# A change to a kernel

A Trainium2 kernel in raw Bass. Each change is traced through the code before it is run; then its result is given, and at the end why.

## The inputs

From the reference program:

~~~python
kernel_name = 'mk_gnn_resnorm_d2_gnn_r8_ac1039'
_drawn_inputs = setup_inputs
def setup_inputs(seed: int=0):
    np.random.seed(seed)
    _w = jnp.asarray
    def _rec_inputs():
        import jax
        import jax.numpy as jnp
        _gk = jax.random.key(seed)
        x = -0.0009044 + 1 * jax.random.normal(jax.random.fold_in(_gk, 1), (12500, 32), jnp.float32)
        src = jax.random.randint(jax.random.fold_in(_gk, 2), (400000,), 0, 12500, jnp.int32)
        dst = jax.random.randint(jax.random.fold_in(_gk, 3), (400000,), 0, 12500, jnp.int32)
        _o = jnp.argsort(dst, stable=True)
        src = src[_o]
        dst = dst[_o]
        edge_attr_32 = -9.77346e-05 + 0.999888 * jax.random.normal(jax.random.fold_in(_gk, 12), (400000, 32), jnp.float32)
        return (x, src, dst, edge_attr_32)
    x, src, dst, edge_attr_32 = _rec_inputs()
    def _L0_gnn_setup():
        import jax, jax.numpy as jnp
        import numpy as np
        N_NODES = 6250
        N_EDGES = 200000
        D_FEAT = 32
        key = jax.random.key(seed)
        k1, k2, k3, k4 = jax.random.split(key, 4)
        node_feat = jax.random.normal(k1, (N_NODES, D_FEAT), dtype=jnp.float32)
        edge_feat = jax.random.normal(k2, (N_EDGES, D_FEAT), dtype=jnp.float32)
        eps = jnp.zeros((1,), dtype=jnp.float32)
        src = jax.random.randint(k3, (N_EDGES,), 0, N_NODES, dtype=jnp.int64)
        dst = jax.random.randint(k4, (N_EDGES,), 0, N_NODES, dtype=jnp.int64)
        return {'node_feat': node_feat, 'edge_feat': edge_feat, 'eps': eps, 'src': src, 'dst': dst}
    _L0_gnn_all = _L0_gnn_setup()
    _L0_gnn_in = {k: v for k, v in _L0_gnn_all.items() if k in ('eps',)}
    del _L0_gnn_all
    def _L1_gnn_setup():
        import jax, jax.numpy as jnp
        import numpy as np
        N_NODES = 12500
        key = jax.random.key(seed)
        k1, k2, k3 = jax.random.split(key, 3)
        node_f = jax.random.normal(k1, (N_NODES, 32), dtype=jnp.float32)
        src = jax.random.randint(k2, (200000,), 0, N_NODES, dtype=jnp.int64)
        dst = jax.random.randint(k3, (200000,), 0, N_NODES, dtype=jnp.int64)
        return {'node_f': node_f, 'src': src, 'dst': dst}
    _L1_gnn_all = _L1_gnn_setup()
    _L1_gnn_in = {k: v for k, v in _L1_gnn_all.items() if k in ()}
    del _L1_gnn_all
    return {'x': x, 'src': src, 'dst': dst, 'edge_attr_32': edge_attr_32, 'L0_gnn_eps': _L0_gnn_in['eps']}
def setup_inputs(seed=0):
    import zlib
    import numpy as np
    out = dict(_drawn_inputs(seed))
    spreads = {}
    factors = {}
    for name, (base, spread) in spreads.items():
        noise = np.random.default_rng([zlib.crc32(name.encode()), seed]).standard_normal(out[name].shape)
        drawn = base * np.exp(spread * noise) if base else spread * noise
        out[name] = jnp.asarray(drawn.astype(out[name].dtype))
    for name, factor in factors.items():
        out[name] = (out[name] * factor).astype(out[name].dtype)
    return out
~~~

## The kernel

This version passes the check below. Parts that the changes do not touch are left out, as marked.

~~~python
import concourse.bass as bass
from concourse import mybir
from contextlib import ExitStack
F32, BF16, F16, I32, U32 = mybir.dt.float32, mybir.dt.bfloat16, mybir.dt.float16, mybir.dt.int32, mybir.dt.uint32
ALU = mybir.AluOpType
ACT = mybir.ActivationFunctionType
AX = mybir.AxisListType
P = 128
PARTS = 3
SPAN = 5
LN_EPS = 1e-5
ROUND = 12582912.0
def build(nc, x, src, dst, edge, eps, out, table, x1):
    N, D = x.shape
    E = src.shape[0]
    J = 25
    GE = P * J
    G = E // GE
    W = P
    X = 32
    L = X - 1
    WD = 108
    Y = 512 - WD
    YQ = Y // 4
    C = -(-N // P)
    DE = D + 1
    D3 = PARTS * D
    TAIL = N - (P - 1) * C
    JA = 13
    R = X + D3
    BANDS = [(0, P - 16), (P - 16, P - 1)]
    NC = G
    TP = 100
    JT = GE // TP
    KEYS = C * SPAN
    CH = 8
    CC, CS = C // 2, CH * SPAN
    HB = JT // CH - 1
    BT, LT = HB * CH, CH
    BP, CP, LP = BT // 2, CH // 2, LT // 2
    HT = [JT // 2, JT - JT // 2]
    HS = [n * SPAN for n in HT]
# ... lines 43 to 47 left out
    stash = [nc.dram_tensor(f"stash{k}", ((NC + 1) // 2, P, HB, 2, CC * CS), BF16, kind="Internal").ap() for k in range(2)]
    degree_d = nc.dram_tensor("degree_d", (L * Y,), F32, kind="Internal").ap()
    with ExitStack() as ctx:
        def allocators(stack):
            return (lambda name, shape, dt=F32: stack.enter_context(nc.sbuf_tensor(name, shape, dt)),
                    lambda name: stack.enter_context(nc.psum_tensor(name, [P, 512], F32)))
        sb, pb = allocators(ctx)
        def sem(name):
            return ctx.enter_context(nc.semaphore(name))
# ... lines 57 to 60 left out
        low = sb("low", [P, 2])
        ident = sb("ident", [P, P])
        fold = sb("fold", [D3, D])
        fold_r = sb("fold_r", [R, DE])
        ones = sb("ones", [P, 1])
        ones_row = sb("ones_row", [1, P])
        iota_bank = pb("iota_ps")
        row_words = iota_bank[:, 0:KEYS // 2]
        iota_ps = row_words.bitcast(F16)
        eps_t = sb("eps_t", [P, 1])
        ln_eps = sb("ln_eps", [P, 1])
        A1 = 64
        acc_all = sb("acc", [A1 + D, P * C + W])
        acc, acc_1 = acc_all[0:DE, :], acc_all[A1:A1 + D, :]
        r_out = sb("r_out", [P, C])
        r_in = sb("r_in", [P, C])
# ... lines 77 to 97 left out
            def __init__(self, s):
                self.s, self.n = s, 0
            def __call__(self, ins):
                ins.then_inc(self.s, 1)
                self.n += 1
                return self.n
        V, A, PE = Tally(s_v), Tally(s_a), Tally(s_pe)
        def last_dim(ap, n):
            return ap.unsqueeze(2).to_broadcast([ap.shape[0], ap.shape[1], n])
        def tiles_of(ap, n):
            return ap.unsqueeze(1).to_broadcast([ap.shape[0], n, ap.shape[1]])
# ... lines 109 to 119 left out
        def load_edges(sp, g, edge_d, s):
            e0 = g * GE
            sp.dma_start(edge_d.rearrange("p j d -> p (j d)"),
                         edge[bass.ds(e0, GE), :].rearrange("(p j) d -> p (j d)", p=P)).then_inc(s, 16)
# ... lines 124 to 136 left out
        with nc.Block() as block:
            @block.gpsimd
            def _(gp):
                gp.iota(iota_i, [[1, P]], base=0, channel_multiplier=0).then_inc(s_const, 1)
                gp.iota(col_i[:, :], [[0, 1]], base=0, channel_multiplier=1).then_inc(s_const, 1)
                gp.iota(keys_i, [[1, KEYS]], base=0, channel_multiplier=0).then_inc(s_const, 1)
            @block.vector
            def _(ve):
                V(ve.memset(ones[:, :], 1.0))
                n = V(ve.memset(fold_r[:, :], 0.0))
                ve.wait_ge(s_v, n)
                V(ve.memset(fold_r[0:1, D:DE], 1.0))
                V(ve.memset(ones_row[:, :], 1.0))
                V(ve.memset(ln_eps[:, :], LN_EPS))
                ve.wait_ge(s_const, 3)
                V(ve.tensor_copy(iota[:, :], iota_i))
                n = V(ve.tensor_copy(key_16, keys_i))
                ve.wait_ge(s_v, n)
                V(ve.tensor_copy(row_words, key_16.bitcast(F32)))
                V(ve.tensor_copy(col[:, :], col_i[:, :]))
                for q, m in enumerate((D, SPAN)):
                    n = V(ve.tensor_scalar(high[:, q:q + 1], col_i[:, :], 0.5 - m / 2, 1.0 / m, ALU.add, ALU.mult))
                ve.wait_ge(s_v, n)
                n = V(ve.tensor_scalar(high[:, :], high[:, :], ROUND, ROUND, ALU.add, ALU.subtract))
                V(ve.tensor_scalar(ident[:, :], iota[:, :], col[:, 0:1], None, ALU.is_equal))
                ve.wait_ge(s_v, n)
                for q, m in enumerate((D, SPAN)):
                    n = V(ve.scalar_tensor_tensor(low[:, q:q + 1], high[:, q:q + 1], -float(m), col[:, :], ALU.mult, ALU.add))
                ve.wait_ge(s_v, n)
                V(ve.tensor_scalar(fold[:, :], iota[0:D3, 0:D], low[0:D3, 0:1], None, ALU.is_equal))
                n = V(ve.tensor_scalar(fold_r[:, 0:D], iota[:, 0:D], low[:, 0:1], None, ALU.is_equal))
                ve.wait_ge(s_v, n)
                V(ve.memset(fold_r[0:X, 0:D], 0.0))
        n_const = V.n
        def load_counts(sp, slot, use, h):
            sp.dma_start(counts[:, slot, 0:HB, h * CC:(h + 1) * CC, :].rearrange("p q c d -> p q (c d)"),
                         stash[slot][bass.ds(use, 1), :, :, h, :].squeeze(0)).then_inc(l_load[slot][h], 16)
        def layer_0():
# ... lines 175 to 183 left out
            def builds(g):
                return not isinstance(g, int) or g < G
            def sends(g):
                return not isinstance(g, int) or 1 <= g <= G
            def adds(g):
                return not isinstance(g, int) or 2 <= g
            def loads(slot, u):
                return u + 1 if slot else u
# ... lines 192 to 196 left out
            with ExitStack() as own:
# ... lines 198 to 226 left out
                agg, agg_degree = agg_bank[:, 0:WD], agg_bank[0:X, WD:WD + Y]
                folded = fold_bank[0:DE, 0:WD]
                taken = sb("taken", [R, WD])
                sum_ps = pb("sum_ps")[:, 0:JA * D].rearrange("p (j d) -> p j d", d=D)
                built = [own.enter_context(nc.psum_tensor(f"built{k}", [P, 2, 512], F32)) for k in range(2)]
# ... lines 232 to 255 left out
                IN = 64
                TB = 512 // NC
                ROUNDS = [(what, t, min(TB, JT - t)) for what in range(2) for t in range(0, JT, TB)]
                HALVES = [(0, JA), (JA, J)]
                def prepare_dve(ve):
                    def after(ins):
                        ve.wait_ge(s_v, V(ins))
# ... lines 263 to 294 left out
                def prepare_pe(te):
                    te.wait_ge(s_v, n_first)
                    PE(te.transpose(misc[0:JT, 0:NC], c_first[:, :], ident[0:NC, 0:NC]))
                    te.wait_ge(s_v, n_keys)
                    for k, (what, t, m) in enumerate(ROUNDS):
                        if k >= 2:
                            te.wait_ge(s_a, k - 1)
                        for q in range(m):
                            turned = (c_hi, c_key)[what][:, t + q, :]
                            last = te.transpose(turn[k % 2][0:TP, q * NC:(q + 1) * NC], turned, ident[0:NC, 0:NC])
                        PE(last)
                    te.wait_ge(s_v, n_base)
                    PE(te.matmul(spread[:, 0:G], ones_row[:, :], first[0:1, :], start=True, stop=True))
                    te.wait_ge(s_v, n_bad)
                    for h in range(2):
                        te.matmul(misc[0:HS[h], h * NC:(h + 1) * NC], pick[:, h, 0:HS[h]], first[:, :], start=True, stop=True)
                    PE(te.matmul(misc[0:1, 2 * NC:2 * NC + 1], bad[:, :], ones[0:NC, :], start=True, stop=True))
                def part(n, h):
                    j0, j1 = HALVES[h]
                    return msg[:, j0:j1, X + n * D:X + (n + 1) * D]
                def half(h):
                    return sum_ps[:, 0:HALVES[h][1] - HALVES[h][0], :]
                with nc.Block() as block:
# ... lines 318 to 322 left out
                        def tables(g, k):
                            ve.tensor_copy(hk_g[:, k, :, :, :], hk_all[:, :, 0:BT, bass.ds(g, 1)].to_broadcast([TP, 2, BT, 2])).then_inc(z_keys, 1)
                            ve.wait_ge(z_keys, g + 1)
# ... lines 326 to 340 left out
                            def left(h):
                                ve.wait_ge(z_part0[h], g)
                                ve.scalar_tensor_tensor(half(h), half(h), 0.0, part(0, h), ALU.max, ALU.subtract).then_inc(z_left[h], 1)
                            def last_part(h):
                                ve.wait_ge(z_part1[h], g)
                                ve.tensor_tensor(part(2, h), half(h), part(1, h), ALU.subtract).then_inc(z_part2[h], 1)
# ... lines 347 to 354 left out
                            def dst_hot(h):
                                j0, j1 = HALVES[h]
                                one_hot(ve, hot[:, j0:j1, 0:WD], rel[:, j0:j1, :], iota_ps)
                            def hi_hot(h):
                                j0, j1 = HALVES[h]
                                one_hot(ve, hot[:, j0:j1, WD:WD + Y], s_hi[:, j0:j1, :], iota_ps)
# ... lines 361 to 398 left out
                                if sends(g):
                                    left(0)
                                    indices()
                                if adds(g):
                                    sums_out()
                                if builds(g):
                                    chunk(g, k, 2)
                                if sends(g):
                                    last_part(0)
                                    ve.wait_ge(z_idx[3], g)
                                    dst_hot(0)
                                    add(1)
                                    hi_hot(0)
                                    left(1)
                                    lo_hot(0).then_inc(z_hot, 1)
                                    hi_hot(1)
                                    lo_hot(1)
                                    dst_hot(1)
                                    last_part(1)
                            if adds(g):
                                base = ve.value_load(first_i[0:1, bass.ds(g - 2, 1)], min_val=0, max_val=N - 1)
                                ve.wait_ge(z_folded, g - 1)
                                window = acc[:, bass.ds(base, WD)]
                                ve.tensor_tensor(window, window, folded, ALU.add)
                                ve.tensor_reduce(counted[D:DE, bass.ds(g - 2, 1)], folded[D:DE, :], AX.X, ALU.add).then_inc(z_acc, 1)
                            if not isinstance(g, int) or g + 1 < G:
                                tables(g + 1, 1 - k)
                                chunk(g + 1, 1 - k, 0)
                        turns(ve, step)
                        ve.wait_ge(z_acc, G)
                        n = V(ve.tensor_reduce(count[D:DE, :], counted[D:DE, :], AX.X, ALU.add))
                        ve.wait_ge(s_v, n)
                        V(ve.tensor_scalar(lost[D:DE, :], count[D:DE, :], float(E), None, ALU.not_equal))
                    @block.sync
                    def _(sp):
                        def load_ids(g, slot, n, s):
                            for p0, p1 in [(0, P - 1), (P - 1, P)]:
                                for ids, ids_d in ((src, src_t), (dst, dst_t)):
                                    sp.dma_start(ids_d[p0:p1, slot:slot + n, :],
                                                 ids[bass.ds(g * GE, n * GE)].rearrange("(k p j) -> p k j", k=n, j=J)[p0:p1]).then_inc(s, 16)
                        def load_edge(g, slot, n, s_e):
                            sp.dma_start(edge_t[:, slot:slot + n, :, :].rearrange("p k j d -> p k (j d)"),
                                         edge[bass.ds(g * GE, n * GE), :].rearrange("(k p j) d -> p k (j d)", k=n, j=J)).then_inc(s_e, 16)
                        load_ids(0, 0, 1, z_in0)
                        sp.dma_start(c_dst.rearrange("g j p -> g (j p)"), dst.rearrange("(g e) -> g e", e=GE)).then_inc(s_prep[0], 16)
                        sp.dma_start(c_src.rearrange("g j p -> g (j p)"), src.rearrange("(g e) -> g e", e=GE)).then_inc(s_prep[1], 16)
                        load_ids(1, 1, 1, z_in[0])
                        load_edge(0, 0, 1, z_edge0)
                        load_edge(1, 1, 1, z_edge[0])
                        load_ids(2, 2, 2, z_in[1])
                        load_edge(2, 2, 2, z_edge[1])
                        sp.dma_start(eps_t[:, :], eps.unsqueeze(0).to_broadcast([P, 1])).then_inc(s_x, 16)
                        def step(g, slot, u):
                            if slot % 2 == 0 and (not isinstance(g, int) or 2 <= g < G - 2):
                                sp.wait_ge(z_copy[1], g)
                                sp.sem_inc(s_mark, 1)
                                sp.wait_ge(z_idx[3], g)
                                n = 1 if isinstance(g, int) and g + 3 == G else 2
                                load_ids(g + 2, (slot + 2) % 4, n, z_in[1 - slot // 2])
                                load_edge(g + 2, (slot + 2) % 4, n, z_edge[1 - slot // 2])
                            if builds(g):
                                sp.wait_ge(z_counts[BP - 1], g + 1)
                                sp.dma_start(stash[slot % 2][bass.ds(u * 2 + slot // 2, 1), :, :, :, :].squeeze(0).rearrange("p q h x -> p (q h x)"),
                                             stage[:, slot % 2, :, :, :].rearrange("p q c d -> p (q c d)")).then_inc(z_stash[slot % 2], 16)
                        turns(sp, step)
                        for k in range(2):
                            sp.wait_ge(z_stash[k], (NC + 1 - k) // 2 * 16)
                        sp.wait_ge(z_clear, 1)
                        for p0, p1 in BANDS:
                            sp.dma_start(x_0[p0:p1, :, :].rearrange("p c d -> p (c d)"),
                                         x[p0 * C:p1 * C, :].rearrange("(p c) d -> p (c d)", c=C)).then_inc(s_x, 16)
                        sp.dma_start(x_0[P - 1:P, 0:TAIL, :].rearrange("p c d -> p (c d)"),
                                     x[(P - 1) * C:N, :].rearrange("(p c) d -> p (c d)", p=1)).then_inc(s_x, 16)
                    @block.gpsimd
                    def _(gp):
                        for h in range(2):
                            gp.iota(pick_i[:, h, :], [[1, max(HT)], [0, SPAN]], base=h * HT[0], channel_multiplier=0).then_inc(s_const, 1)
                        def step(g, slot, u):
                            if builds(g):
                                loaded(gp, z_in, z_in0, slot, u + 1, IN)
                                gp.sem_inc(s_mark, 1)
                                if not isinstance(g, int) or g >= 4:
                                    gp.wait_ge(z_sum[1], g - 3)
                                    gp.sem_inc(s_mark, 1)
                                if not isinstance(g, int) or g >= 5:
                                    gp.wait_ge(z_agg, g - 1)
                                    gp.sem_inc(s_mark, 1)
                                gathers(gp, 0, J, x[:, :], rows[:, slot, :, :], src_t[:, slot, :], z_rows[slot])
                        turns(gp, step)
                    @block.scalar
                    def _(sc):
                        for k, (what, t, m) in enumerate(ROUNDS):
                            sc.wait_ge(s_pe, k + 2)
                            A(sc.activation(hk_all[:, what, t:t + m, :],
                                            turn[k % 2][0:TP, 0:m * NC].rearrange("p (t g) -> p t g", g=NC), ACT.Copy))
                        def step(g, slot, u):
                            prev = (slot + 3) % 4
                            def copy(h):
                                j0, j1 = HALVES[h]
                                if h == 0:
                                    loaded(sc, z_edge, z_edge0, prev, loads(slot, u), 16)
                                if h == 1 or adds(g):
                                    sc.wait_ge(z_part2[1 - h], g - 1 + h)
                                sc.activation(half(h), edge_t[:, prev, j0:j1, :], ACT.Copy).then_inc(z_copy[h], 1)
                            def first_part(h):
                                sc.wait_ge(z_sum[h], g)
                                if h == 0 and adds(g):
                                    sc.wait_ge(z_agg, g - 1)
                                sc.activation(part(0, h), half(h), ACT.Relu).then_inc(z_part0[h], 1)
                            def second_part(h):
                                sc.wait_ge(z_left[h], g)
                                sc.activation(part(1, h), half(h), ACT.Copy).then_inc(z_part1[h], 1)
                            def evict(n0, n1):
                                if not builds(g):
                                    return
                                for n in range(n0, n1):
                                    q, d0 = n // CP, n % CP * 2 * SPAN
                                    if n == 0 and not (isinstance(g, int) and g < 2):
                                        sc.wait_ge(z_stash[slot % 2], (u * 2 + slot // 2) * 16)
                                    sc.wait_ge(z_built[n], g + 1)
                                    sc.activation(stage[:, slot % 2, q, :, d0:d0 + 2 * SPAN].rearrange("p c (b d) -> p b c d", b=2),
                                                  built[n % 2][:, :, 0:KEYS].rearrange("p b (c d) -> p b c d", d=SPAN), ACT.Copy).then_inc(z_counts[n], 1)
                            if sends(g):
                                copy(0)
                            evict(0, 1)
                            if sends(g):
                                first_part(0)
                            evict(1, 2)
                            if sends(g):
                                second_part(0)
                            evict(2, 5)
                            if sends(g):
                                copy(1)
                            evict(5, 6)
                            if sends(g):
                                first_part(1)
                            evict(6, 7)
                            if sends(g):
                                second_part(1)
                            evict(7, BP)
                        turns(sc, step)
                    @block.tensor
                    def _(te):
                        te.wait_ge(s_v, n_const)
                        prepare_pe(te)
                        def step(g, slot, u):
                            def fold_sums():
                                if adds(g):
                                    te.wait_ge(z_taken, g - 1)
                                    te.matmul(folded, fold_r[:, :], taken[:, :], start=True, stop=True).then_inc(z_folded, 1)
                            def sum_up(j0, j1):
                                if not sends(g):
                                    return
                                for j in range(j0, j1):
                                    if j == 0:
                                        te.wait_ge(z_hot, g)
                                    if j == JA:
                                        te.wait_ge(z_part2[1], g)
                                    last = te.matmul(agg_bank[:, :], msg[:, j, :], hot[:, j, :], start=(j == 0), stop=(j == J - 1))
                                if j1 == J:
                                    last.then_inc(z_agg, 1)
                            if not builds(g):
                                fold_sums()
                                sum_up(0, J)
                                return
                            for n in range(BP):
                                if n == 2 * CP:
                                    fold_sums()
                                r = (slot * HB + n // CP) % 2
                                if n % CP == 0:
                                    te.wait_ge(z_chunk[n // CP], g + 1)
                                if n >= 2:
                                    te.wait_ge(z_counts[n - 2], g + 1)
                                elif not (isinstance(g, int) and g == 0):
                                    te.wait_ge(z_counts[BP + n - 2], g)
                                for b in range(2):
                                    t = n % CP * 2 + b
                                    last = te.matmul(built[n % 2][:, b, 0:KEYS], b_hot[:, r, t, :], key_hot[:, r, t, :], start=True, stop=True)
                                last.then_inc(z_built[n], 1)
                                if n >= BP - 3:
                                    sum_up((n - BP + 3) * 3, (n - BP + 4) * 3)
                            sum_up(9, J)
                        turns(te, step)
                general_sums(0, x[:, :], J, DE, (src_t, dst_t, rows, quot, hot[:, :, 0:W], agg_bank[:, 0:W]), edge_t, msg[:, :, X:R], msg[:, :, 0:1])
        n_first = n_keys = n_base = n_bad = n_ready = 0
        def layer_1():
            LAST = NC + 1
            pairs = NC // 2 - 1
            def each(engine, step, last):
                step(1, 1, 0)
                with engine.Fori(0, pairs) as i:
                    for slot in range(2):
                        step(i * 2 + (2 + slot), slot, i + 1)
                for k in range(2 + 2 * pairs, last + 1):
                    step(k, k % 2, k // 2)
            def within(k, lo, hi):
                return not isinstance(k, int) or lo <= k <= hi
            with ExitStack() as own:
                sb, pb = allocators(own)
                src_t = sb("src_1", [P, 1, J1], I32)
                dst_t = sb("dst_1", [P, 1, J1], I32)
                rows = sb("rows_1", [P, 1, J1, D3], BF16)
                rel = sb("rel_1", [P, J1])
                dst_hot = sb("dst_hot_1", [P, J1, W], BF16)
                hk_g = sb("hk_g1", [TP, 2, 2, LT, 2], F16)
                hi_hot = sb("hi_hot_1", [TP, 2, LT, P], BF16)
                key_hot = big[0:TP, 2 * C * D:2 * C * D + LT * KEYS].bitcast(BF16).rearrange("p (s t m) -> p s t m", s=2, t=LT)
                prod = sb("prod", [D3, JT * SPAN])
                slots = sb("slots", [HS[0], 2, PARTS, D], BF16)
                slot_left = sb("slot_left", [HS[0], 2, D])
                place_hot = sb("place_hot", [HS[0], 2, WD], BF16)
                built = [own.enter_context(nc.psum_tensor(f"built_1{k}", [P, 2, 512], F32)) for k in range(2)]
                sums = [pb(f"applied{k}") for k in range(2)]
                applied = [bank[0:D3, 0:JT * SPAN] for bank in sums]
                agg = sums[0][A1:A1 + D, 0:W]
                small = pb("small")
                slot_ps = small[0:HS[0], 0:2 * D].rearrange("s (h d) -> s h d", d=D)
                put = small[A1:A1 + D, 2 * D:2 * D + WD]
                l_keys = sem("l_keys")
                l_chunk = sem("l_chunk")
                l_part = sem("l_part")
                l_place = sem("l_place")
                l_moved = sem("l_moved")
                l_root = sem("l_root")
                l_rin = sem("l_rin")
                l_built = sem("l_built")
                l_half = sem("l_half")
                l_slot = sem("l_slot")
                l_put = sem("l_put")
                l_counts = sem("l_counts")
                l_prod = sem("l_prod")
                y = x_0
                sq = big[:, C * D:2 * C * D].rearrange("p (c d) -> p c d", d=D)
                stat = sb("stat0", [P, C])
                var = sb("var0", [P, C])
                scale = sb("scale0", [P, C])
                turn = [sums[0], sums[1], small]
                degree_ps = built[1][:, 1, :]
                degree_t = sb("degree_t", [YQ, 4, X])
                f_turn = sem("f_turn")
                f_used = sem("f_used")
                f_eps = sem("f_eps")
                f_count = sem("f_count")
                f_turned = sem("f_turned")
                f_degree_d = sem("f_degree_d")
                f_degree = sem("f_degree")
                f_root = sem("f_root")
                f_stat = sem("f_stat")
                f_centred = sem("f_centred")
                f_squares = sem("f_squares")
                f_var = sem("f_var")
                f_dev = sem("f_dev")
                f_scale = sem("f_scale")
                f_left = sem("f_left")
                f_part = sem("f_part")
                f_table = sem("f_table")
                def part_of(h, n):
                    c0, c1 = PART[h]
                    return x_parts[:, c0:c1, n * D:(n + 1) * D]
                def build_first(te, n):
                    if n >= 2:
                        te.wait_ge(l_counts, n - 1)
                    for b in range(2):
                        t = 2 * n + b
                        last = te.matmul(built[n % 2][:, b, 0:KEYS], hi_hot[:, 0, t, :], key_hot[:, 0, t, :], start=True, stop=True)
                    last.then_inc(l_built, 1)
                def copy_first(sc, n):
                    d0 = n * 2 * SPAN
                    sc.wait_ge(l_built, n + 1)
                    sc.activation(counts[:, 0, HB, :, d0:d0 + 2 * SPAN].rearrange("p c (b d) -> p b c d", b=2),
                                  built[n % 2][:, :, 0:KEYS].rearrange("p b (c d) -> p b c d", d=SPAN), ACT.Copy).then_inc(l_counts, 1)
                def normalize_pe(te):
                    for q in range(4):
                        last = te.transpose(degree_ps[0:YQ, q * X:(q + 1) * X], degree[:, q * YQ:(q + 1) * YQ], ident[0:X, 0:X])
                    last.then_inc(f_count, 1)
                    for k, (c0, n) in enumerate(FR):
                        if k >= 3:
                            te.wait_ge(f_used, k - 2)
                        for t in range(n):
                            last = te.transpose(turn[k % 3][:, t * DE:(t + 1) * DE], acc[:, c0 + t:c0 + t + (P - 1) * C + 1:C], ident[0:DE, 0:DE])
                        last.then_inc(f_turn, 1)
                        if 3 <= k < 3 + LP:
                            if k == 3:
                                te.wait_ge(l_chunk, 1)
                                te.wait_ge(f_turned, 2)
                            build_first(te, k - 3)
                    te.wait_ge(f_used, len(FR))
                def normalize_dve(ve, chunk):
                    def sums(k):
                        c0, n = FR[k]
                        bank = turn[k % 3][:, 0:n * DE].rearrange("p (t m) -> p t m", m=DE)
                        ve.wait_ge(f_turn, k + 1)
                        ve.scalar_tensor_tensor(y[:, c0:c0 + n, :], x_0[:, c0:c0 + n, :], eps_t[:, 0:1], bank[:, :, 0:D], ALU.mult, ALU.add)
                        ve.tensor_scalar(r_in[:, c0:c0 + n], bank[:, :, D], 1.0, None, ALU.max).then_inc(f_used, 1)
                    def mean(h):
                        c0, c1 = PART[h]
                        ve.wait_ge(f_used, (CUT, len(FR))[h])
                        ve.tensor_reduce(stat[:, c0:c1], y[:, c0:c1, :], AX.X, ALU.add).then_inc(f_stat, 1)
                        ve.wait_ge(f_stat, 2 * h + 1)
                        ve.tensor_scalar(stat[:, c0:c1], stat[:, c0:c1], 1.0 / D, None, ALU.mult).then_inc(f_stat, 1)
                    def centred(h):
                        c0, c1 = PART[h]
                        ve.wait_ge(f_stat, 2 * h + 2)
                        ve.tensor_tensor(y[:, c0:c1, :], y[:, c0:c1, :], wide(stat, c0, c1), ALU.subtract).then_inc(f_centred, 1)
                    def variance(h):
                        c0, c1 = PART[h]
                        ve.wait_ge(f_squares, h + 1)
                        ve.tensor_reduce(var[:, c0:c1], sq[:, c0:c1, :], AX.X, ALU.add).then_inc(f_var, 1)
                    def scaled(h):
                        c0, c1 = PART[h]
                        ve.wait_ge(f_dev, h + 1)
                        ve.reciprocal(rstd[:, c0:c1], rstd[:, c0:c1]).then_inc(f_scale, 1)
                        ve.wait_ge(f_scale, 2 * h + 2)
                        ve.tensor_tensor(scale[:, c0:c1], rstd[:, c0:c1], r_out[:, c0:c1], ALU.mult).then_inc(f_scale, 1)
                        ve.wait_ge(f_scale, 2 * h + 3)
                        ve.tensor_tensor(sq[:, c0:c1, :], y[:, c0:c1, :], wide(scale, c0, c1), ALU.mult).then_inc(f_left, 1)
                    def left(h, after_left, after_part):
                        c0, c1 = PART[h]
                        ve.wait_ge(f_left, after_left)
                        ve.wait_ge(f_part, after_part)
                        ve.tensor_tensor(sq[:, c0:c1, :], sq[:, c0:c1, :], part_of(h, 0), ALU.subtract).then_inc(f_left, 1)
                    def last_part(h, after_left, after_part):
                        c0, c1 = PART[h]
                        ve.wait_ge(f_left, after_left)
                        ve.wait_ge(f_part, after_part)
# ... lines 724 to 754 left out
                    def squares(h):
                        c0, c1 = PART[h]
                        sc.wait_ge(f_centred, h + 1)
                        sc.activation(sq[:, c0:c1, :], y[:, c0:c1, :], ACT.Square).then_inc(f_squares, 1)
                    def deviation(h):
                        c0, c1 = PART[h]
                        sc.wait_ge(f_var, h + 1)
                        sc.activation(rstd[:, c0:c1], var[:, c0:c1], ACT.Sqrt, bias=ln_eps[:, 0:1], scale=1.0 / D).then_inc(f_dev, 1)
# ... lines 763 to 793 left out
                with nc.Block() as block:
                    @block.sync
                    def _(sp):
                        def step(k, slot, use):
                            if not within(k, 2, NC - 1):
                                return
                            for h in range(2):
                                sp.wait_ge(l_half, k * 2 + (h - 3))
                                load_counts(sp, slot, use, h)
                        normalize_sp(sp)
                        each(sp, step, NC - 1)
                    @block.vector
                    def _(ve):
                        ve.sem_inc(l_moved, 1)
                        def chunk(k, slot):
                            ve.tensor_copy(hk_g[:, slot, :, :, :], hk_all[:, :, BT:JT, bass.ds(k, 1)].to_broadcast([TP, 2, LT, 2])).then_inc(l_keys, 1)
                            ve.wait_ge(l_keys, k + 1)
                            if within(k, 2, NC - 1):
                                ve.wait_ge(l_built, k * LP - LP)
                            one_hot(ve, hi_hot[:, slot, :, :], hk_g[:, slot, 0, :, :], iota_ps)
                            one_hot(ve, key_hot[:, slot, :, :], hk_g[:, slot, 1, :, :], iota_ps).then_inc(l_chunk, 1)
                        def step(k, slot, use):
                            if within(k, 2, NC + 1):
                                for h in range(2):
                                    ve.tensor_scalar(place_hot[0:HS[h], h, :], iota[0:HS[h], 0:WD], place[0:HS[h], h, bass.ds(k - 2, 1)], None, ALU.is_equal)
                                ve.wait_ge(l_slot, k - 1)
                                ve.tensor_copy(slots[:, :, 0, :], slot_ps).then_inc(l_part, 1)
                                ve.wait_ge(l_part, k * 3 - 5)
                                ve.tensor_tensor(slot_left[:, :, :], slot_ps, slots[:, :, 0, :], ALU.subtract).then_inc(l_part, 1)
                                ve.wait_ge(l_part, k * 3 - 4)
                                ve.tensor_copy(slots[:, :, 1, :], slot_left[:, :, :]).then_inc(l_part, 1)
                                ve.wait_ge(l_part, k * 3 - 3)
                                ve.tensor_tensor(slots[:, :, 2, :], slot_left[:, :, :], slots[:, :, 1, :], ALU.subtract).then_inc(l_place, 1)
                            if within(k, 0, NC - 2):
                                chunk(k + 1, 1 - slot)
                            if within(k, 2, NC + 1):
                                first = ve.value_load(first_i[0:1, bass.ds(k - 2, 1)], min_val=0, max_val=N - 1)
                                ve.wait_ge(l_put, k - 1)
                                ve.wait_ge(l_moved, k - 1)
                                window = acc_1[:, bass.ds(first, WD)]
                                ve.tensor_tensor(window, window, put, ALU.add).then_inc(l_moved, 1)
                            if isinstance(k, int) and k == NC - 1:
                                ve.tensor_tensor(x_0[:, :, :], x_0[:, :, :], wide(rstd, 0, C), ALU.mult).then_inc(l_rin, 1)
                                ve.wait_ge(l_root, 1)
                                ve.reciprocal(r_in[:, :], r_in[:, :]).then_inc(l_rin, 1)
                        normalize_dve(ve, chunk)
                        each(ve, step, LAST)
                    @block.scalar
                    def _(sc):
                        def step(k, slot, use):
                            if isinstance(k, int) and k == NC - 1:
                                sc.activation(r_in[:, :], r_in[:, :], ACT.Sqrt).then_inc(l_root, 1)
                            if within(k, 0, NC - 1):
                                for n in range(LP):
                                    d0 = n * 2 * SPAN
                                    sc.wait_ge(l_built, k * LP + (n + 1))
                                    sc.activation(counts[:, slot, HB, :, d0:d0 + 2 * SPAN].rearrange("p c (b d) -> p b c d", b=2),
                                                  built[n % 2][:, :, 0:KEYS].rearrange("p b (c d) -> p b c d", d=SPAN), ACT.Copy).then_inc(l_counts, 1)
                            if within(k, 1, NC):
                                sc.wait_ge(l_half, k * 2)
                                if within(k, 2, NC):
                                    sc.wait_ge(l_slot, k - 1)
                                sc.activation(prod[:, :], applied[slot], ACT.Copy).then_inc(l_prod, 1)
                        normalize_act(sc)
                        each(sc, step, LAST)
                    @block.tensor
                    def _(te):
                        def step(k, slot, use):
                            other = 1 - slot
                            building = within(k, 0, NC - 1)
                            applying = within(k, 1, NC)
                            placing = within(k, 2, NC + 1)
                            def build(n):
                                if not building:
                                    return
                                if n == 0:
                                    te.wait_ge(l_chunk, k + 1)
                                if not (isinstance(k, int) and k * LP + n < 2):
                                    te.wait_ge(l_counts, k * LP + (n - 1))
                                for b in range(2):
                                    t = 2 * n + b
                                    last = te.matmul(built[n % 2][:, b, 0:KEYS], hi_hot[:, slot, t, :], key_hot[:, slot, t, :], start=True, stop=True)
                                last.then_inc(l_built, 1)
                            def apply(c0, c1):
                                if not applying:
                                    return
                                if c0 == 0:
                                    te.wait_ge(l_counts, k * LP)
                                    if within(k, 3, NC):
                                        te.wait_ge(l_prod, k - 2)
                                if isinstance(k, int) and k == 1 and c0 in (0, CC):
                                    te.wait_ge(f_table, 1 + c0 // CC)
                                if c0 in (0, CC):
                                    te.wait_ge(l_load[other][c0 // CC], (use + slot) * 16)
                                for c in range(c0, c1):
                                    last = te.matmul(applied[slot].rearrange("m (q d) -> m q d", d=CS), x_parts[:, c, :],
                                                     counts[:, other, :, c, :], start=(c == 0), stop=(c == C - 1))
                                if c1 % CC == 0:
                                    last.then_inc(l_half, 1)
                            def fold_slots():
                                if not placing:
                                    return
                                te.wait_ge(l_prod, k - 1)
                                te.wait_ge(l_moved, k - 1)
                                for h in range(2):
                                    last = te.matmul(slot_ps[:, h, :], prod[:, h * HS[0]:h * HS[0] + HS[h]],
                                                     fold[:, :], start=True, stop=True)
                                last.then_inc(l_slot, 1)
                            def put_slots():
                                if not placing:
                                    return
                                te.wait_ge(l_place, k - 1)
                                for h in range(2):
                                    for m in range(PARTS):
                                        last = te.matmul(put, slots[:, h, m, :], place_hot[:, h, :], start=(h + m == 0), stop=(h + m == PARTS))
                                last.then_inc(l_put, 1)
                            apply(0, CC // 2)
                            fold_slots()
                            build(0)
                            build(1)
                            apply(CC // 2, CC)
                            build(2)
                            apply(CC, CC + CC // 2)
                            build(3)
                            put_slots()
                            apply(CC + CC // 2, C)
# ... lines 920 to 922 left out
        def general_sums(layer, nodes, n, M, buffers, edge_t, msg, one):
# ... lines 924 to 929 left out
            B = 4 if layer == 0 else 1
            IN = 48 if layer == 0 else 32
            VT = B + 3 * C
# ... lines 933 to 940 left out
                def _(sp):
                    if layer == 1:
                        sp.wait_ge(s_out, 32)
                    with when_lost(sp):
                        with sp.Fori(0, groups) as g:
                            sp.wait_ge(g_v, g * VT + 1)
                            load_indices(sp, g, n, src_t[:, 0, 0:n], dst_t[:, 0, 0:n], None, g_in)
                            if layer == 0:
                                load_edges(sp, g, edge_t[:, 0, :, :], g_in)
                @block.gpsimd
                def _(gp):
                    with when_lost(gp):
                        with gp.Fori(0, groups) as g:
                            gp.wait_ge(g_in, (g + 1) * IN)
                            gp.sem_inc(s_mark, 1)
                            gathers(gp, 0, n, nodes, rows[:, 0, :, :], src_t[:, 0, :], g_rows)
                @block.vector
                def _(ve):
                    with when_lost(ve):
                        ve.memset(total[0:M, :], 0.0).then_inc(g_v, 1)
                        with ve.Fori(0, groups) as g:
                            v = g * VT + 1
                            ve.wait_ge(g_in, (g + 1) * IN)
                            ve.tensor_copy(rel[:, 0:n], dst_t[:, 0, 0:n]).then_inc(g_v, 1)
                            if layer == 0:
                                ve.wait_ge(g_rows, (g + 1) * (16 * n))
                                ve.tensor_tensor(edge_t[:, 0, :, :], edge_t[:, 0, :, :], rows[:, 0, :, :], ALU.add).then_inc(g_v, 1)
                                ve.wait_ge(g_a, g * 2 + 1)
                                ve.scalar_tensor_tensor(edge_t[:, 0, :, :], edge_t[:, 0, :, :], 0.0, msg[:, :, 0:D], ALU.max, ALU.subtract).then_inc(g_v, 1)
                                ve.wait_ge(g_a, g * 2 + 2)
                                ve.tensor_tensor(msg[:, :, 2 * D:D3], edge_t[:, 0, :, :], msg[:, :, D:2 * D], ALU.subtract).then_inc(g_v, 1)
                            with ve.Fori(0, C) as w:
                                u = v + B + w * 3
                                ve.wait_ge(g_v, u)
                                ve.tensor_tensor(dst_hot[:, 0:n, :], tiles_of(iota[:, :], n), last_dim(rel[:, 0:n], W), ALU.is_equal).then_inc(g_v, 1)
                                ve.wait_ge(g_v, u + 1)
                                ve.tensor_scalar(rel[:, 0:n], rel[:, 0:n], float(W), None, ALU.subtract).then_inc(g_v, 1)
                                ve.wait_ge(g_pe, g * C + w + 1)
                                window = total[0:M, bass.ds(w * W, W)]
                                ve.tensor_tensor(window, window, agg[0:M, :], ALU.add).then_inc(g_v, 1)
                if layer == 0:
                    @block.scalar
                    def _(sc):
                        with when_lost(sc):
                            with sc.Fori(0, groups) as g:
                                sc.wait_ge(g_v, g * VT + 3)
                                sc.activation(msg[:, :, 0:D], edge_t[:, 0, :, :], ACT.Relu).then_inc(g_a, 1)
                                sc.wait_ge(g_v, g * VT + 4)
                                sc.activation(msg[:, :, D:2 * D], edge_t[:, 0, :, :], ACT.Copy).then_inc(g_a, 1)
                @block.tensor
                def _(te):
                    with when_lost(te):
                        with te.Fori(0, groups) as g:
                            if layer == 1:
                                te.wait_ge(g_rows, (g + 1) * (16 * n))
                                te.sem_inc(s_mark, 1)
                            with te.Fori(0, C) as w:
                                te.wait_ge(g_v, g * VT + w * 3 + (B + 2))
                                for j in range(n):
                                    for m in range(PARTS):
                                        part = (msg if layer == 0 else rows[:, 0, :, :])[:, j, m * D:(m + 1) * D]
                                        last = te.matmul(agg[0:D, :], part, dst_hot[:, j, :], start=(j + m == 0), stop=(j == n - 1 and m == PARTS - 1))
                                    if layer == 0:
                                        last = te.matmul(agg[D:DE, :], one[:, j, :], dst_hot[:, j, :], start=(j == 0), stop=(j == n - 1))
                                last.then_inc(g_pe, 1)
        TC = 14
        FR = [(c, min(TC, C - c)) for c in range(0, C, TC)]
        CUT = 4
        PART = [(0, CUT * TC), (CUT * TC, C)]
        def wide(ap, c0, c1):
            return ap[:, c0:c1].unsqueeze(2).to_broadcast([P, c1 - c0, D])
        def finish_1():
            with ExitStack() as own:
# ... lines 1014 to 1027 left out
                with nc.Block() as block:
                    @block.tensor
                    def _(te):
                        for k, (c0, n) in enumerate(FR):
                            if k >= 4:
                                te.wait_ge(h_used, k - 3)
                            for t in range(n):
                                last = te.transpose(turn[k % 4][:, t * D:(t + 1) * D], acc_1[:, c0 + t:c0 + t + (P - 1) * C + 1:C], ident[A1:A1 + D, A1:A1 + D])
                            last.then_inc(h_turn, 1)
                    @block.vector
                    def _(ve):
                        def normed(k):
                            c0, n = FR[k]
                            ve.wait_ge(h_turn, k + 1)
                            ve.tensor_tensor(y[:, c0:c0 + n, :], turn[k % 4][:, 0:n * D].rearrange("p (t m) -> p t m", m=D),
                                             wide(r_in, c0, c0 + n), ALU.mult).then_inc(h_used, 1)
                        def summed(h):
                            c0, c1 = PART[h]
                            ve.wait_ge(h_used, (CUT, len(FR))[h])
                            ve.tensor_tensor(y[:, c0:c1, :], y[:, c0:c1, :], x_n[:, c0:c1, :], ALU.add).then_inc(h_summed, 1)
                        def variance(h):
                            c0, c1 = PART[h]
                            ve.wait_ge(h_squares, h + 1)
                            ve.tensor_reduce(var[:, c0:c1], sq[:, c0:c1, :], AX.X, ALU.add).then_inc(h_var, 1)
                        def result(h):
                            c0, c1 = PART[h]
                            ve.wait_ge(h_dev, h + 1)
                            ve.reciprocal(rstd[:, c0:c1], rstd[:, c0:c1]).then_inc(h_rstd, 1)
                            ve.wait_ge(h_rstd, h + 1)
                            ve.tensor_tensor(x_n[:, c0:c1, :], y[:, c0:c1, :], wide(rstd, c0, c1), ALU.mult).then_inc(h_done, 1)
                        for k in range(CUT):
                            normed(k)
                        summed(0)
                        for k in range(CUT, len(FR)):
                            normed(k)
                        summed(1)
                        variance(0)
                        result(0)
                        variance(1)
                        result(1)
                    @block.scalar
                    def _(sc):
                        def squares(h):
                            c0, c1 = PART[h]
                            sc.wait_ge(h_summed, h + 1)
                            sc.activation(sq[:, c0:c1, :], y[:, c0:c1, :], ACT.Square).then_inc(h_squares, 1)
                        def deviation(h):
                            c0, c1 = PART[h]
                            sc.wait_ge(h_var, h + 1)
                            sc.activation(rstd[:, c0:c1], var[:, c0:c1], ACT.Sqrt, bias=ln_eps[:, 0:1], scale=1.0 / D).then_inc(h_dev, 1)
                        squares(0)
                        squares(1)
                        deviation(0)
                        deviation(1)
                    @block.sync
                    def _(sp):
                        stores = 0
                        for h, (c0, c1) in enumerate(PART):
                            sp.wait_ge(h_done, h + 1)
                            for p0, p1 in BANDS:
                                sp.dma_start(out[p0 * C:p1 * C, :].rearrange("(p c) d -> p (c d)", c=C)[:, c0 * D:c1 * D],
                                             x_n[p0:p1, c0:c1, :].rearrange("p c d -> p (c d)")).then_inc(s_out, 16)
                                stores += 1
                            if c0 < TAIL:
                                t1 = min(c1, TAIL)
                                sp.dma_start(out[(P - 1) * C + c0:(P - 1) * C + t1, :].rearrange("(p c) d -> p (c d)", p=1),
                                             x_n[P - 1:P, c0:t1, :].rearrange("p c d -> p (c d)")).then_inc(s_out, 16)
                                stores += 1
                        sp.wait_ge(s_out, 32 + 16 * stores)
        with ExitStack() as later:
            with nc.psum_tensor("fold_bank", [P, 512], F32) as fold_bank:
                layer_0()
            counts = later.enter_context(nc.sbuf_tensor("counts", [P, 2, HB + 1, C, CS], BF16))
            layer_1()
        finish_1()
_INS = ['x', 'src', 'dst', 'edge_attr_32', 'L0_gnn_eps']
def kernel(**inputs):
# ... lines 1105 to 1110 left out
    for name in _INS:
        a = _np.ascontiguousarray(inputs[name])
        arrays[f"in_{name}"] = a
        args.append(nc.dram_tensor(f"in_{name}", a.shape, _mybir.dt.from_np(a.dtype), kind="ExternalInput").ap())
    n, d = inputs['x'].shape
    out = nc.dram_tensor("out", (n, d), _mybir.dt.float32, kind="ExternalOutput").ap()
    padded = -(-n // P) * P
    table = nc.dram_tensor("table", (padded, PARTS * d), _mybir.dt.bfloat16, kind="Internal").ap()
    x1 = nc.dram_tensor("x1", (padded, d), _mybir.dt.float32, kind="Internal").ap()
# ... lines 1120 to 1123 left out
~~~

## The check

Each version is built for the chip and then run in the instruction-level simulator with its race detector on. The run must end, and the outputs must be finite and agree with the reference within bounds. A version can fail by a data race, a semaphore race, a deadlock, NaN or inf, wrong values, a read of memory that it has not written, or a refusal by the build. The simulator fills memory that was never written with NaN and refuses most reads of bytes that still belong to an earlier tile.

## Change 1, to the kernel above

~~~diff
--- before.py
+++ after.py
@@ -541,6 +541,10 @@
                     def _(te):
                         te.wait_ge(s_v, n_const)
                         prepare_pe(te)
+                        spare = ident[:, :].bitcast(BF16)
+                        def idle_products(n):
+                            for _ in range(n):
+                                te.matmul(fold_bank[A1:P, 0:256], spare[:, 0:P - A1], spare[:, :], start=True, stop=True)
                         def step(g, slot, u):
                             def fold_sums():
                                 if adds(g):
@@ -557,6 +561,7 @@
                                     last = te.matmul(agg_bank[:, :], msg[:, j, :], hot[:, j, :], start=(j == 0), stop=(j == J - 1))
                                 if j1 == J:
                                     last.then_inc(z_agg, 1)
+                                    idle_products(6)
                             if not builds(g):
                                 fold_sums()
                                 sum_up(0, J)
@@ -575,6 +580,7 @@
                                     t = n % CP * 2 + b
                                     last = te.matmul(built[n % 2][:, b, 0:KEYS], b_hot[:, r, t, :], key_hot[:, r, t, :], start=True, stop=True)
                                 last.then_inc(z_built[n], 1)
+                                idle_products(6)
                                 if n >= BP - 3:
                                     sum_up((n - BP + 3) * 3, (n - BP + 4) * 3)
                             sum_up(9, J)
~~~

### Trace

1. Hunk 1 adds `spare = ident[:, :].bitcast(BF16)` and `idle_products(n)`, which issues n matmuls into `fold_bank[A1:P, 0:256]`, that is partitions 64 to 127, columns 0 to 255. Hunk 2 calls `idle_products(6)` after the `z_agg` increment in `sum_up`. Hunk 3 calls it after each `last.then_inc(z_built[n], 1)`. No semaphore, slot or allocation is added.

2. Operand shapes. `ident` is [128, 128] F32, so the bitcast gives [128, 256] BF16. The stationary operand `spare[:, 0:P - A1]` is [128, 64], the moving operand `spare[:, :]` is [128, 256], and the output is [64, 256] F32, 1 KiB of a 2 KiB bank. It starts at partition 64, a legal column tile, with 64 columns. The free size is below 512. All operands are legal for TensorE.

3. Who writes `spare`? `V(ve.tensor_scalar(ident[:, :], ...))` runs in the constants block, before `n_const = V.n`. The tensor block begins with `te.wait_ge(s_v, n_const)`, so every half-word is written. An F32 1.0 splits into bf16 0 and 1.0, and 0.0 into zeros, so no NaN arises. The printed lines write `ident` nowhere else.

4. Names: `fold_bank` is bound by `with nc.psum_tensor("fold_bank", ...)` in `build` around `layer_0()`, and `folded = fold_bank[0:DE, 0:WD]` already uses that closure. `A1` is 64 there. Both resolve.

5. Are `last` and the increments disturbed? In `sum_up`, `last.then_inc(z_agg, 1)` precedes the call; in the build loop `last.then_inc(z_built[n], 1)` precedes it too. `idle_products` has no `last` of its own and increments nothing. All wait counts are unchanged, so no new cycle or ambiguous increment appears. Idle products wait on nothing and merely delay the PE.

6. Sizes: G = 400000 / 3200 = 125, JT = 32, HB = 3, BT = 24, BP = 12, CP = 4. First trip g = 0: n = 0..11 each add 6 matmuls, no `sum_up`. Middle trip g = 50: 72 after builds, then `sum_up(0, 3)`, `(3, 6)`, `(6, 9)` at n = 9, 10, 11, and `sum_up(9, J)` adds 6. Last: g = 125 has `fold_sums(); sum_up(0, J)` and 6 more; g = 126 only folds.

7. Does an idle product break the open `agg_bank` group? At n = 9, after j = 0..2, idle products come between accumulating matmuls. They use `start=True`, which by the Trainium skill's PSUM page clears only the bank holding the output, on the quadrants written. That is `fold_bank`, quadrants 2 and 3; `agg_bank` is a different bank and keeps its bits.

8. Does it damage `folded`? It covers partitions 0 to 32, quadrants 0 and 1. Idle products touch quadrants 2 and 3 only. The fold itself is one matmul with `start=True, stop=True`. No bytes or bits are shared.

9. Does the PE write collide with DVE's read? At g = 50, `fold_sums()` runs at n = 8 and raises `z_folded`; DVE then does `ve.tensor_tensor(window, window, folded, ALU.add)` and a reduce while the PE issues idle products after builds n = 8 to 11. Nothing orders them, so they can overlap in one bank. The Trainium skill's PSUM page says that a collision is per bank and 32-partition quadrant, and that different quadrants of one bank ran clean. DVE holds 0 and 1, the PE holds 2 and 3: not a collision.

10. Could preparation still be reading `fold_bank`? `misc`, `spread` and `turn` are defined in left-out lines; with eight banks taken (iota, agg, fold, sum, and four for `built`) they alias something. In PE order all of `prepare_pe` precedes the idle products, and the first of those comes after `te.wait_ge(z_chunk[n // CP], g + 1)`, which DVE raises. `prepare_dve` is partly left out, and so is its position before chunk 0; no printed line shows a late reader of partitions 64 to 127.

11. Back to back idle products overwrite one region from one engine; the skill's TensorE page says that matmuls complete in program order. Nothing reads these partitions. After `layer_0` the bank is released and `layer_1` begins in a new `nc.Block()`; the printed first writes to its PSUM tensors come from the PE as well.

12. Weighing: no certain fault was found. The riskiest access is the unordered PE write beside DVE's read of `folded` in the same bank, closed by `fold_bank[A1:P, 0:256]` with A1 = 64 against `fold_bank[0:DE, 0:WD]`. The remaining doubt is a bank rule coarser than quadrants, or a hidden alias in preparation. The forecast is a pass.

Verdict before the run: it passes the check (chance of passing: 82 in 100).

### Result

The version passed the check. It also gave the right result on a Trainium2 chip.

## Why change 1 passed

A near version failed with a data race:

~~~text
PsumBankConflict: PSUM bank conflict (core 0): PE WRITE(iota_ps) and the earlier DVE READ(iota_ps) both use PSUM bank 0, partitions 0-31, and nothing orders them: the earlier instruction is DVE instruction #45 and engine PE is only synchronized with DVE instructions through #43.
Prior Instruction I-142 : DVE TensorTensor out=[dt.bfloat16@x_parts_set+3920:[[9408, 100], [1, 3920]]] in=[dt.float16@iota_ps_set:[[1024, 100], [0, 8], [1, 490]], dt.float16@hk_g_set+64:[[192, 100], [2, 8], [0, 245], [1, 2]]] op=AluOpType.is_equal  update:S[z_chunk1]++1
[cut]
~~~

From that version to this one:

~~~diff
--- before.py
+++ after.py
@@ -545,5 +545,5 @@
                         def idle_products(n):
                             for _ in range(n):
-                                te.matmul(iota_bank[:, 256:512], spare[:, 0:P], spare[:, :], start=True, stop=True)
+                                te.matmul(fold_bank[A1:P, 0:256], spare[:, 0:P - A1], spare[:, :], start=True, stop=True)
                         def step(g, slot, u):
                             def fold_sums():
~~~

The likeliest break was a PE write meeting a DVE read in one bank. `fold_sums()` runs at n = 8 and raises `z_folded`; DVE then adds and reduces `folded`, while the idle products after builds 8 to 11 wait on nothing from those reads. Both use `fold_bank`. What keeps them apart is the output `fold_bank[A1:P, 0:256]`: A1 = 64, so it covers quadrants 2 and 3, while `fold_bank[0:DE, 0:WD]` covers partitions 0 to 32, quadrants 0 and 1.

The rule is from the Trainium skill's PSUM page: engines collide per bank and 32-partition quadrant, at disjoint columns too. `start=True` likewise clears bits only in its own bank and quadrants, so the open `agg_bank` group is untouched.

The near version wrote `iota_bank[:, 256:512]` on all partitions. Its message names PE WRITE(iota_ps) against DVE READ(iota_ps) in bank 0, partitions 0-31, and the prior instruction is an `is_equal` over 100 partitions that updates `z_chunk1`. The columns were disjoint (`iota_ps` fills 245 words), but bank and quadrants were shared, with PE synchronized only through DVE #43 and the read at #45. The changed matmul line moves the write out of that bank, to quadrants 2 and 3 of `fold_bank`, which the printed loop's DVE code does not read. The chip run also gave the right result.

The trace in hindsight. Step 9 decided it: it found the unordered overlap in `fold_bank` and closed it by quadrant, with the right rule. Step 7 places its example one trip early: at n = 9 the idle products come before `sum_up(0, 3)`, so the first that follow j = 0..2 are those of n = 10. The counts hold on recount: 400000 / 3200 = 125 groups, BP = 12, and 12 × 6 = 72 idle products after builds. Step 10 rested on left-out lines for `misc`, `spread` and `turn`, and said so; step 11's statement that nothing reads those partitions rests on the printed lines only. The passes show no harm from a hidden alias in these runs. Step 12's doubt about a coarser bank rule is settled for the checker by this pass, and the right result on the chip agrees with the skill page.

To carry over. When filler matmuls are added that wait on nothing, compare their output's bank and 32-partition quadrants with every unordered DVE or ACT access to that bank; disjoint columns do not separate them, disjoint quadrants do.
